# A change to a kernel

A Trainium2 kernel in raw Bass. Each change is traced through the code before it is run; then its result is given, and at the end why.

## The inputs

From the reference program:

~~~python
kernel_name = 'mk_flamingo_gated_d4_seqx_r8_1d4021'
~~~

The reference program's inputs, by name, type and shape:

~~~text
x: float32 [8, 256, 128]
ctx_1024: float32 [8, 256, 128]
mask_BxS2_if0: int32 [8, 256]
g_xattn: float32 [4]
g_ffn: float32 [4]
L0_ffn_ew: float32 [6, 3]
L0_ffn_act_w: float32 [6]
L0_ffn_We: float32 [20, 128, 128]
L0_ffn_be: float32 [20, 128]
L0_ffn_Wq: float32 [6, 128, 128]
L0_ffn_Wk: float32 [6, 128, 128]
L0_ffn_Wv: float32 [6, 128, 128]
L0_ffn_Wo: float32 [6, 128, 128]
L0_ffn_ln_g: float32 [128]
L0_ffn_ln_b: float32 [128]
L1_xattn_ln_gamma: float32 [128]
L1_xattn_ln_beta: float32 [128]
L1_xattn_w_q: float32 [128, 1024]
L1_xattn_w_kv: float32 [128, 2048]
L1_xattn_w_out: float32 [1024, 128]
L1_xattn_b_out: float32 [128]
L1_xattn_gate: float32 [1]
L1_ffn_clip_x: float32 [1]
L1_ffn_clip_down: float32 [1]
L1_ffn_w_gate: float32 [352, 128]
L1_ffn_w_up: float32 [352, 128]
L1_ffn_w_down: float32 [128, 352]
L2_xattn_W: float32 [128, 128]
L2_xattn_b: float32 [128]
L2_ffn_w1: float32 [512, 128]
L2_ffn_b1: float32 [512]
L2_ffn_w2: float32 [128, 512]
L2_ffn_b2: float32 [128]
L3_xattn_Wq: float32 [128, 128]
L3_xattn_bq: float32 [128]
L3_xattn_Wk: float32 [128, 128]
L3_xattn_bk: float32 [128]
L3_xattn_Wv: float32 [128, 128]
L3_xattn_bv: float32 [128]
L3_xattn_Wo: float32 [128, 128]
L3_xattn_bo: float32 [128]
L3_ffn_r1_w: float32 [64, 134]
L3_ffn_r1_b: float32 [64]
L3_ffn_r2_w: float32 [32, 64]
L3_ffn_w_up: float32 [32, 512, 128]
L3_ffn_w_down: float32 [32, 128, 256]
L3_ffn_a_up: float32 [16, 256, 128]
L3_ffn_a_down: float32 [16, 128, 128]
~~~

## The kernel

This version passes the check below. Parts that the changes do not touch are left out, as marked.

~~~python
from contextlib import ExitStack
import numpy as np
import concourse.bass as bass
from concourse import mybir
from concourse.alu_op_type import AluOpType as ALU
STAGES = 8
F32 = mybir.dt.float32
BF16 = mybir.dt.bfloat16
U32 = mybir.dt.uint32
I32 = mybir.dt.int32
ACT = mybir.ActivationFunctionType
AX = mybir.AxisListType.X
RMAX = bass.bass_isa.ReduceOp.max
ds = bass.ds
P = 128
B, S, D = 8, 256, 128
NT = B * S // P
# ... lines 18 to 20 left out
Q_SLOTS = ((0, 3), (3, 2), (5, 1))
class Heads:
# ... lines 23 to 28 stand in the diff
        self.pad = PARTS * dh
        self.top = self.pad + 1
        self.end = self.pad + 3
# ... lines 32 to 48 stand in the diff
        def sb(name, shape, dt=F32, scope=ctx):
            return scope.enter_context(nc.sbuf_tensor(name, shape, dt))
        sems = {}
        def sem(name):
            if name not in sems:
                sems[name] = ctx.enter_context(nc.semaphore(name))
            return sems[name]
        bank = [ctx.enter_context(nc.psum_tensor(f"bank{i}", [P, 512], F32)) for i in range(8)]
        bank16 = [b[:, :].bitcast(BF16) for b in bank]
        ident = sb("ident", [P, P])
# ... lines 59 to 62 left out
        ones = sb("ones", [P, P])
        gates = sb("gates", [P, 8])
# ... lines 65 to 71 stand in the diff
        QT = sb("QT", [P, 8, S], BF16)
        KT = sb("KT", [P, 2, 8, S], BF16)
        QpT = sb("QpT", [P, 8, S], BF16)
        Pt = sb("Pt", [P, 4, 512])
        Mx = sb("Mx", [P, 2, 16])
        Rden = sb("Rden", [P, 2, 16])
        rest = sb("rest", [P, 2 * S])
        st1 = sb("st1", [P, 256])
        st2 = sb("st2", [P, 256])
        st3 = sb("st3", [P, 256])
        stage_done = sem("stage_done")
        dma_in = sem("dma_in")
        dma_out = sem("dma_out")
        full = {"A": sem("full_act"), "D": sem("full_dve")}
        evac = {"A": sem("evac_act"), "D": sem("evac_dve")}
        ln_ask, ln_answer = sem("ln_ask"), sem("ln_answer")
        dve_chain, act_chain, pool_chain = sem("dve_chain"), sem("act_chain"), sem("pool_chain")
        q_split, k_split = sem("q_split"), sem("k_split")
        tpA_full, tpA_free = sem("tpA_full"), sem("tpA_free")
# ... lines 91 to 96 stand in the diff
                self.eng, self.chain = eng, chain
                self.links = 0
# ... lines 99 to 105 left out
            def link(self, ins):
                self.links += 1
                ins.then_inc(self.chain, 1)
                self.eng.wait_ge(self.chain, self.links)
            def barrier(self):
                self.barriers += 1
                self.eng.drain().then_inc(stage_done, 1)
# ... lines 113 to 132 left out
                self.eng.wait_ge(full[me], self.emptied[me])
                return j % 8
# ... lines 135 to 141 stand in the diff
            r, t = st3[:, 0:n], st2[:, 0:n]
            v.link(d.reciprocal(r, st2[:, 0:n]))
# ... lines 144 to 147 left out
        def rstd_act(a, n):
            a.eng.wait_ge(ln_ask, a.count("ln"))
            a.eng.activation(st2[:, 0:n], st2[:, 0:n], ACT.Sqrt).then_inc(ln_answer, 1)
        def bc(ap, shape):
            return ap.to_broadcast(shape)
        def ln_dve(v, src, dst, tmp, eps):
# ... lines 154 to 160 left out
            v.link(d.tensor_reduce(m, tmp, AX, ALU.add))
            rstd_dve(v, m, NT, eps, 1.0 / D)
            v.link(d.tensor_tensor(dst, dst, bc(st3[:, 0:NT].unsqueeze(2), sh), ALU.mult))
# ... lines 164 to 174 stand in the diff
        def att_pool(g, L, base, pad=None):
            e = g.eng
            H2 = 2 * L.H
            r = rest[:, :].rearrange("p (x h d) -> p x h d", x=2, d=L.dh)
            assert H2 * L.dh == S
            for n in range(B):
# ... lines 181 to 188 left out
                if n >= 2:
                    e.wait_ge(tpQ_full, 2 * (base["N"] + n - 1))
# ... lines 191 to 193 left out
                e.tensor_tensor(A[:, :, 5:6], rq, A[:, :, 3:4], ALU.subtract).then_inc(q_split, 1)
                if n >= 1:
                    e.wait_ge(tpA_full, 4 * (base["N"] + n))
# ... lines 197 to 200 left out
                if pad is not None:
                    Kp = Kst[:].rearrange("p t u (g c) -> p t (u g) c", g=L.per)[:, :, :, L.pad:L.pad + 1]
# ... lines 203 to 218 stand in the diff
                return slice(r0, r0 + n), h // L.per
            def transposes(src, b, done):
# ... lines 221 to 234 left out
            def scores_by_key(h, kt):
                rs, u = rows(h, L.end)
                o = bank[2 + h % 2]
                for t in range(2):
                    q0 = P if (L.causal and t == 1) else 0
                    last = pe.matmul(o[:, t * S:t * S + S - q0], kt[rs, u, t * P:(t + 1) * P],
                                     QpT[rs, u, q0:S], start=True, stop=not L.causal,
                                     skip_group_check=True)
                    if L.causal:
# ... lines 244 to 264 stand in the diff
                        pe.wait_ge(tpA_free, 4 * (Nb + s) + 3 + t)
                        transposes(Qst[:, par, t], 5 + t, tpQ_full)
                    pe.wait_ge(tpQ_free, 2 * (Nb + s + 1))
                for kind, h in L.order(a, b):
                    if kind == "B":
                        if h >= 2:
# ... lines 271 to 279 stand in the diff
                        if h == 2:
                            pe.wait_ge(k_split, Nb + s + 2)
                        if h >= 2:
# ... lines 283 to 301 stand in the diff
                        w = 3 * P if L.causal else 2 * S
                        act.activation(Pt[:, h % 4, 0:w], bank[2 + h % 2][:, 0:w], ACT.Exp,
                                       scale=L.scale).then_inc(exp_done, 1)
                    elif kind == "T":
                        act.wait_ge(tpA_full, 4 * (Nb + s + 1) + h + 1)
                        dst = QT if h < 2 else KT[:, 1 - par]
# ... lines 308 to 326 stand in the diff
                            d.tensor_reduce(Mx[:, 1, h:h + 1], bank[h % 2][:, S:2 * S], AX,
                                            ALU.max).then_inc(max_done, 1)
# ... lines 329 to 358 stand in the diff
            e = s.eng
            e.dma_start(X[:], x_rows).then_inc(dma_in, 16)
            e.dma_start(ident[:], T["c_ident"]).then_inc(dma_in, 16)
            e.dma_start(cmaskf[:], T["c_mask"].rearrange("a p k -> p a k")).then_inc(dma_in, 16)
            e.dma_start(bmean[:], T["c_bmean"]).then_inc(dma_in, 16)
            e.dma_start(gates[:, 0:4], T["g_xattn"].rearrange("(a n) -> a n", a=1).to_broadcast([P, 4])).then_inc(dma_in, 16)
            e.dma_start(gates[:, 4:8], T["g_ffn"].rearrange("(a n) -> a n", a=1).to_broadcast([P, 4])).then_inc(dma_in, 16)
# ... lines 366 to 389 left out
        L0 = attentions[0]
        def rotate(seat, src, dst, tmp):
            e = seat.eng
            for j in range(2):
                def part(ap, o):
                    return ap.rearrange("p (b j) (h d z) -> p b j h d z", j=2, h=16, z=2)[:, :, j, :, :, o]
                sh = [P, B, 16, 4]
# ... lines 397 to 403 stand in the diff
                seat.link(e.tensor_tensor(t2, xo, s, ALU.mult))
                e.tensor_tensor(ye, t1, t2, ALU.subtract)
# ... lines 406 to 408 left out
        def l0x_sp(s):
            e = s.eng
            e.dma_start(tA[:], T["x_heads"]).then_inc(dma_in, 16)
            e.dma_start(ctxS[:], T["ctx_heads"]).then_inc(dma_in, 16)
            e.dma_start(rope[:], T["c_rope"]).then_inc(dma_in, 16)
# ... lines 414 to 420 stand in the diff
            e.wait_ge(dma_out, 16 * s.count("out", 2 * B))
            e.dma_start(Qf[:], T["s_heads"].rearrange("b h s d -> (b h s d)").rearrange(
                "(t p c) -> p t c", p=P, c=D)).then_inc(dma_in, 16)
            s.count("in", 1)
# ... lines 425 to 431 stand in the diff
            g.barrier()
            att_pool(g, L0, bases[0])
            g.count("in", 1)
            g.barrier()
        def l0x_dve(v):
# ... lines 437 to 442 left out
            d.tensor_reduce(st1[:], xs, AX, ALU.add).then_inc(mean_ask, 1)
# ... lines 444 to 446 left out
            d.tensor_reduce(st1[:], sq, AX, ALU.add).then_inc(mean_ask, 1)
# ... lines 448 to 458 left out
        def l0x_pe(p):
            p.count("in", 3)
            for k in range(2):
                p.eng.wait_ge(mean_ask, k + 1)
                p.eng.matmul(bank[k][:, 0:256], bmean[:], st1[:], start=True, stop=True).then_inc(mean_full, 1)
# ... lines 464 to 504 left out
                return seat.eng.copy(o, b) if me == "A" else seat.eng.tensor_copy(o, b)
# ... lines 506 to 517 left out
                return seat.eng.copy(o, i) if me == "A" else seat.eng.tensor_copy(o, i)
# ... lines 519 to 541 left out
        def l0f_sp(s):
            e = s.eng
            for dst, src in ((We[:], T["L0_ffn_We"].rearrange("e i o -> i e o")),
# ... lines 545 to 553 left out
                e.dma_start(dst, src).then_inc(dma_in, 16)
# ... lines 555 to 558 left out
                s.barrier()
            s.barrier()
# ... lines 561 to 567 stand in the diff
                g.barrier()
                att_pool(g, L, bases[1 + c])
# ... lines 570 to 649 left out
        H1, DH1 = 16, 64
        s2 = ExitStack()
        xnT = sb("xnT", [P, B * S], scope=s2)
        w_q = sb("w_q", [P, H1 * DH1], scope=s2)
        w_kv = sb("w_kv", [P, 2 * H1 * DH1], scope=s2)
        w_out = sb("w_out", [P, 8, D], scope=s2)
# ... lines 656 to 663 stand in the diff
        NMT = sb("NMT", [32, S], BF16, scope=s2)
        gb = sb("gb", [P, 2], scope=s2)
        brow = sb("brow", [P, D], scope=s2)
        g1 = sb("g1", [P, 1], scope=s2)
        s2.close()
        Hb1, Nb1 = hb_, nb_
# ... lines 670 to 676 stand in the diff
        def order1(a, b):
            out = [("N", 0)] if b else []
            for j in range(8):
# ... lines 680 to 683 left out
                for i in range(2):
                    if b:
                        out.append(("B", 2 * j + i))
                    if a and j > 0:
                        out.append(("A", 2 * j - 2 + i))
            if b:
                out.append(("B", 16))
# ... lines 691 to 697 stand in the diff
            for dst, src in ((w_q[:], T["L1_xattn_w_q"]), (w_kv[:], T["L1_xattn_w_kv"]),
                             (w_out[:], T["L1_xattn_w_out"].rearrange("(c p) o -> p c o", p=P)),
# ... lines 700 to 703 left out
                e.dma_start(dst, src).then_inc(dma_in, 16)
# ... lines 705 to 711 left out
            s.barrier()
        def l1x_pool(g):
# ... lines 714 to 720 stand in the diff
        def l1x_pe(p):
# ... lines 722 to 726 left out
            def values(s, par, h):
# ... lines 728 to 741 stand in the diff
                    if kind == "N":
# ... lines 743 to 747 left out
                    elif kind == "P":
                        if i == 0:
                            pe.wait_ge(ctx_in[1 - par], 8 * s + (16 if par == 0 else 24))
                            pe.wait_ge(eo_free, s + 1) if not isinstance(s, int) or s >= 0 else None
# ... lines 752 to 758 stand in the diff
                    elif kind == "V":
                        if i == 0 and b:
                            pe.wait_ge(nm_free, s + 1)
                        if i > 0:
                            pe.wait_ge(vch_free, 4 * (s + 1) + i)
# ... lines 764 to 767 left out
                    elif kind == "A":
                        if i % 2 == 0:
                            pe.wait_ge(prep_dve, 8 * (s + 1) + i // 2 + 1)
                        if i >= 2 or not isinstance(s, int) or s >= 0:
                            pe.wait_ge(l1_max, H1 * (s + 1) + i - 1)
# ... lines 773 to 778 left out
                    elif kind == "B":
                        h = i
                        if h < H1:
                            if h == 0:
                                pe.wait_ge(nm_free, s + 1)
                            if h >= 2:
                                pe.wait_ge(l1_exp, H1 * s + h - 1)
                            r = slice(64 * (h % 2), 64 * (h % 2) + 64)
                            x = qk[r, par, h // 2]
                            for t in range(2):
                                o = bank[2 + h % 2][:, t * S:(t + 1) * S]
                                pe.matmul(o, x[:, S + t * P:S + (t + 1) * P], x[:, 0:S], start=True, stop=False,
                                          skip_group_check=True)
                                last = pe.matmul(o, Esel[:, h, :], NMT[:, :], start=False, stop=True,
                                                 skip_group_check=True)
                            last.then_inc(l1_st, 1)
# ... lines 795 to 823 stand in the diff
            rstd_act(a, NT)
# ... lines 825 to 829 left out
            def step(s, par, na, nb):
                for kind, i in order1(na, nb):
                    if kind == "P":
                        act.wait_ge(prep_full, 8 * (s + 1) + i + 1)
                        act.copy(qk[:, 1 - par, i, :], bank[5][:, :]).then_inc(prep_act, 1)
# ... lines 835 to 853 stand in the diff
            ln_dve(v, X[:], Qf[:], O[:], 1e-5)
            ln_dve(v, Qf[:], Qf[:], O[:], 1e-5)
# ... lines 856 to 858 left out
            v.link(d.tensor_tensor(g1[:], g1[:], gates[:, 1:2], ALU.mult))
            v.link(d.tensor_scalar(brow[:], brow[:], g1[:, 0:1], None, ALU.mult))
            v.link(d.tensor_tensor(X[:], X[:], bc(brow[:].unsqueeze(1), [P, NT, D]), ALU.add))
# ... lines 862 to 875 stand in the diff
                        d.wait_ge(nm_full, s + 1)
                        d.tensor_copy(NMT[:, :], bank16[6][0:32, 0:S]).then_inc(nm_free, 1)
                    elif kind == "P":
                        d.wait_ge(prep_act, 8 * (s + 1) + i + 1)
                        d.tensor_copy(qkb[:, i % 2, :], qk[:, 1 - par, i, :]).then_inc(prep_dve, 1)
                    elif kind == "A":
                        d.wait_ge(l1_sm, H1 * (s + 1) + i + 1)
                        d.tensor_reduce(Mx[:, :, i], bank[i % 2][:, :].rearrange("p (t k) -> p t k", t=2),
                                        AX, ALU.max).then_inc(l1_max, 1)
                    elif kind == "M":
                        d.wait_ge(l1_max, H1 * (s + 2))
                        d.tensor_scalar(NM[:, :, 0, :], Mx[:, :, 0:H1], -1.0, None, ALU.mult).then_inc(nmax_in, 1)
                        d.wait_ge(nmax_in, 2 * (s + 1) + 1)
                        d.scalar_tensor_tensor(out=NM[:, :, 1, :], in0=Mx[:, :, 0:H1], scalar=-1.0,
                                               in1=NM[:, :, 0, :], op0=ALU.mult,
# ... lines 891 to 903 stand in the diff
                self.gated, self.fb, self.names, self.gate = gated, fb, names, gate
# ... lines 905 to 933 left out
        all_ask, all_done = sem("all_ask"), sem("all_done")
        def ffn_sp(s, Q, lay):
            e = s.eng
            for dst, src in lay:
                e.dma_start(dst, src).then_inc(dma_in, 16)
# ... lines 939 to 972 left out
        def everywhere(v, k):
            v.eng.drain().then_inc(all_ask, 1)
            v.eng.wait_ge(all_done, v.count("all"))
        def ffn_dve(v, Q):
            d = v.eng
            fb, F, nw = Q.fb, Q.F, Q.nw
            lo, hi = (-128.0, 127.0) if Q.gated else (0.0, 255.0)
            top = {"apply_absolute_value": Q.gated}
# ... lines 981 to 1062 left out
            cp = seat.eng.copy if me == "A" else seat.eng.tensor_copy
# ... lines 1064 to 1073 left out
        def ffn_pe(p, Q):
# ... lines 1075 to 1103 left out
            for i in range(1 if Q.gated else 2):
                last = pe.matmul(b[:, i * P:(i + 1) * P], ones[:, :], diag[:, i], start=True, stop=True,
                                 skip_group_check=True)
            if Q.gated:
                last = pe.matmul(b[:, P:2 * P], ones[:, :], diag[:, 0], start=True, stop=True,
                                 skip_group_check=True)
# ... lines 1110 to 1160 left out
        def x_sp(s, k):
            for dst, src in x_loads(k):
                s.eng.dma_start(dst, src).then_inc(dma_in, 16)
            s.count("in", len(x_loads(k)))
            for _ in range(3):
                s.barrier()
# ... lines 1167 to 1178 stand in the diff
            g.barrier()
            g.barrier()
        def x_pe(p, k):
            loaded(p, len(x_loads(k)))
            if k == 3:
                p.eng.wait_ge(ln_ready, 1)
# ... lines 1185 to 1194 left out
        def x_act(a, k):
# ... lines 1196 to 1202 left out
            att_act(a, attentions[5 + k], bases[5 + k])
            a.barrier()
# ... lines 1205 to 1211 stand in the diff
            ln_dve(v, X[:], Qf[:], O[:], 1e-5)
            loaded(v, len(x_loads(k)))
            if k == 3:
                d.drain().then_inc(ln_ready, 1)
                empty(v, "D", put_plain(v, "D", ocol))
                def biased(dst, i):
                    def put(c, b):
                        n = D // L.dh
                        if i == 2:
                            o = v_view(L)[:, 4 * c:4 * c + 4, :, 0:L.dh]
                            r = bx[:, i].rearrange("p (h d) -> p h d", d=L.dh).unsqueeze(1)
                            return d.tensor_tensor(o, b.rearrange("p (t h d) -> p t h d", t=4, d=L.dh),
                                                   bc(r, [P, 4, n, L.dh]), ALU.add)
                        return d.tensor_tensor(dst[:, 4 * c:4 * c + 4, :], b.rearrange("p (t c) -> p t c", t=4),
# ... lines 1226 to 1231 stand in the diff
            v.link(d.tensor_tensor(X[:], X[:], bc(bx[:, 3].unsqueeze(1), [P, NT, D]), ALU.add))
            v.barrier()
# ... lines 1234 to 1242 left out
        E, G, CAP, HID = 32, 16, 80, 64
        assert CAP == int(1.25 * B * S / E)
        NTOK = B * S
        s5 = ExitStack()
# ... lines 1247 to 1249 left out
        hr = sb("hr", [HID, NTOK], scope=s5)
        r1 = sb("r1", [P, HID], scope=s5)
# ... lines 1252 to 1258 stand in the diff
        i8 = sb("i8", [P, NT, 8], U32, scope=s5)
        i2 = sb("i2", [P, 2, NT], scope=s5)
# ... lines 1261 to 1280 left out
        m_xt_full, m_xt_free = sem("m_xt_full"), sem("m_xt_free")
        m_up_full, m_sil, m_h = sem("m_up_full"), sem("m_sil"), sem("m_h")
        m_y_full, m_yb, m_sel, m_comb = sem("m_y_full"), sem("m_yb"), sem("m_sel"), sem("m_comb")
        m_w = [sem("m_w_even"), sem("m_w_odd")]
        m_g = [sem(f"m_gathered{i}") for i in range(4)]
        m_chain = sem("m_chain")
        xg_out = sem("xg_out")
        def moe_loads():
# ... lines 1289 to 1295 stand in the diff
                e.dma_start(dst, src).then_inc(dma_in, 16)
            s.count("in", 6)
            def load_group(g, par):
                for dst, src in ((Wup[:, par], T["L3_upT"][ds(g, 1)].rearrange("a p e j -> p (a e) j")),
# ... lines 1300 to 1303 left out
                    e.dma_start(dst, src).then_inc(m_w[par], 16)
# ... lines 1305 to 1331 left out
        def moe_pe(p):
# ... lines 1333 to 1366 left out
            def front(e, u, par):
# ... lines 1368 to 1373 left out
                pe.transpose(bank[4][:, 0:CAP], xg[:, u, 0:D], ident[0:CAP, 0:CAP]).then_inc(m_xt_full, 1)
                pe.wait_ge(m_xt_free, e + 1)
                o = bank[5 + q]
                for k in range(6):
                    w = (Wup[:, par, q, k * P:(k + 1) * P] if k < 2 else Aup[:, par, 0:P] if k == 2 else
                         Wup[:, par, q, (k - 1) * P:k * P] if k < 5 else Aup[:, par, P:2 * P])
                    last = pe.matmul(o[:, k * CAP:(k + 1) * CAP], w, xeT[:, q, :], start=True, stop=True,
                                     skip_group_check=True)
# ... lines 1382 to 1400 left out
            def step(e, u, par, first=False, end=False):
                down(e, u, par)
                if not end:
                    front(e + 1, (u + 1) % 4, ((u + 1) % 4) // 2)
                combine(e, u, first, end)
# ... lines 1406 to 1416 left out
        def moe_act(a):
            act = a.eng
            rstd_act(a, NT)
            act.wait_ge(ln_ask, a.count("ln"))
# ... lines 1421 to 1424 left out
            for c, w in enumerate("ADAD"):
                b = a.take(w, "A")
                if b is not None:
                    act.copy(stT[0:7, c * 512:(c + 1) * 512], bank[b][0:7, :]).then_inc(evac["A"], 1)
# ... lines 1429 to 1432 left out
            act.wait_ge(ln_ask, a.count("ln"))
            act.activation(pr[:], pr[:], ACT.Exp).then_inc(ln_answer, 1)
            a.barrier()
            for c, w in enumerate("ADAD"):
                b = a.take(w, "A")
                if b is not None:
                    act.copy(sc[:, 0, c * 512:(c + 1) * 512], bank[b][0:E, :]).then_inc(evac["A"], 1)
# ... lines 1440 to 1442 left out
            def front(e, u):
# ... lines 1444 to 1447 left out
                act.copy(xeT[:, q, :], bank[4][:, 0:CAP]).then_inc(m_xt_free, 1)
# ... lines 1449 to 1461 left out
        def moe_dve(v):
# ... lines 1463 to 1475 left out
            d.drain().then_inc(ln_ask, 1)
# ... lines 1477 to 1505 left out
            d.tensor_tensor(pr[:], lg, bc(m.unsqueeze(2), she), ALU.subtract).then_inc(evac["D"], 1)
            v.settle()
            d.drain().then_inc(ln_ask, 1)
# ... lines 1509 to 1531 left out
            for c, w in enumerate("ADAD"):
                b = v.take(w, "D")
                if b is not None:
                    d.tensor_copy(sc[:, 0, c * 512:(c + 1) * 512], bank[b][0:E, :]).then_inc(evac["D"], 1)
# ... lines 1536 to 1565 left out
            def back(e, u):
                q = u % 2
                d.wait_ge(m_g[u], 4 * (e - u) + 16)
                d.tensor_tensor(wsl[:, q:q + 1], xg[:, u, D:D + 1], slot[:, 0, ds(e, 1)], ALU.mult).then_inc(m_yb, 1)
# ... lines 1570 to 1579 left out
                d.tensor_tensor(z, y, yb[:, q, 0], ALU.subtract).then_inc(m_chain, 1)
# ... lines 1581 to 1583 left out
                d.tensor_tensor(yb[:, q, 2], z, yb[:, q, 1], ALU.subtract).then_inc(m_yb, 1)
            def step(e, u, end=False):
                back(e, u)
                if not end:
                    front(e + 1, (u + 1) % 4)
                    choose(e + 1, (u + 1) % 4)
# ... lines 1590 to 1598 left out
            d.wait_ge(m_comb, E)
# ... lines 1600 to 1609 left out
        def finish_sp(s):
            s.eng.dma_start(out.rearrange("b (t p) c -> p (b t) c", p=P), X[:]).then_inc(dma_out, 16)
# ... lines 1612 to 1756 left out
    arrays, T = {}, {}
    for name, a in laid.items():
        arrays[f"in_{name}"] = a
        T[name] = nc.dram_tensor(f"in_{name}", a.shape, _mybir.dt.from_np(a.dtype), kind="ExternalInput").ap()
# ... lines 1761 to 1766 left out
~~~

## The check

Each version is built for the chip and then run in the instruction-level simulator with its race detector on. The run must end, and the outputs must be finite and agree with the reference within bounds. A version can fail by a data race, a semaphore race, a deadlock, NaN or inf, wrong values, a read of memory that it has not written, or a refusal by the build. The simulator fills memory that was never written with NaN and refuses most reads of bytes that still belong to an earlier tile.

## Change 1, to the kernel above

~~~diff
--- before.py
+++ after.py
@@ -23,6 +23,7 @@
     def __init__(self, dh, causal):
         self.dh, self.causal = dh, causal
         self.H = D // dh
+        self.halves = self.H // 8
         self.units = 8
         self.per = self.H // self.units
         self.cols = P // self.per
@@ -32,17 +33,34 @@
         self.scale = float(dh) ** -0.5
     def order(self, a, b):
         H = self.H
-        if not a:
-            return [("B", h) for h in range(H)]
+        out = []
         if not b:
             return [("T", k) for k in range(4)] + [("A", h) for h in range(H)]
-        out = [("B", h) for h in range(H // 2)] + [("T", 0), ("T", 1), ("B", H // 2), ("T", 2), ("T", 3)]
-        nxt = H // 2 + 1
-        for h in range(H):
-            out.append(("A", h))
-            if h % 2 == 1 and nxt < H:
-                out.append(("B", nxt))
-                nxt += 1
+        def batch(h):
+            out.append(("B", h))
+            if h == 8:
+                out.append(("O", 0))
+            if h == 9:
+                out.append(("R", 0))
+        if a:
+            for h in range(H // 2):
+                batch(h)
+            out.extend([("T", 0), ("T", 1)])
+            batch(H // 2)
+            out.extend([("T", 2), ("T", 3)])
+            nxt = H // 2 + 1
+            for h in range(H):
+                out.append(("A", h))
+                if h % 2 == 1 and nxt < H:
+                    batch(nxt)
+                    nxt += 1
+                    if nxt == H:
+                        out.append(("O", H // 8 - 1))
+        else:
+            for h in range(H):
+                batch(h)
+            out.append(("O", H // 8 - 1))
+        out.append(("R", H // 8 - 1))
         return out
 def flamingo(nc, T, out):
     with ExitStack() as ctx:
@@ -65,7 +83,8 @@
         X = sb("X", [P, NT, D])
         Qf = sb("Qf", [P, NT, D])
         Kf = sb("Kf", [P, NT, D])
-        V = sb("V", [P, NT * 144])
+        V = sb("V", [P, NT * 16 * 32])
+        OT = sb("OT", [P, 2, S])
         O = sb("O", [P, NT, D])
         Qst = sb("Qst", [P, 2, 2, 8, P], BF16)
         Kst = sb("Kst", [P, 2, 8, P], BF16)
@@ -91,6 +110,7 @@
         tpQ_full, tpQ_free = sem("tpQ_full"), sem("tpQ_free")
         sm_full, max_done, max_in = sem("sm_full"), sem("max_done"), sem("max_in")
         st_full, exp_done, pv_done, norm_done = sem("st_full"), sem("exp_done"), sem("pv_done"), sem("norm_done")
+        ot_free, rt_full = sem("ot_free"), sem("rt_full")
         mean_ask, mean_full = sem("mean_ask"), sem("mean_full")
         class Seat:
             def __init__(self, eng, chain=None):
@@ -135,7 +155,6 @@
         def rstd_dve(v, var, n, eps, scale):
             d = v.eng
             v.link(d.tensor_scalar(var, var, scale, eps, ALU.mult, ALU.add))
-            d.sem_inc(ln_ask, 1) if False else None
             v.link(d.tensor_copy(st2[:, 0:n], var))
             d.drain().then_inc(ln_ask, 1)
             d.wait_ge(ln_answer, v.count("ln"))
@@ -164,11 +183,13 @@
         def stack(ap, L):
             return ap.rearrange("p t u (g c) -> p (t u g) c", g=L.per)
         def v_view(L):
-            return V[:, 0:NT * L.H * (L.dh + 1)].rearrange("p (t h e) -> p t h e", t=NT, e=L.dh + 1)
+            return V[:, 0:NT * L.H * 32].rearrange("p (t h e) -> p t h e", t=NT, e=32)
         def stack_fill(g, L, pad_bias=None):
             e = g.eng
             g.link(e.memset(Qst[:], 0.0))
             g.link(e.memset(Kst[:], 0.0))
+            g.link(e.memset(V[:, 0:NT * L.H * 32], 0.0))
+            g.link(e.memset(v_view(L)[:, :, :, L.dh:L.dh + 1], 1.0))
             for t in range(2):
                 g.link(e.memset(stack(Qst[:, t], L)[:, :, L.pad:L.pad + 1], 1.0))
             g.link(e.memset(stack(Kst[:], L)[:, :, L.top:L.end], 1.0))
@@ -203,16 +224,12 @@
                     g.link(e.tensor_copy(Kp, bc(pad[:, 2 * n:2 * n + 2].unsqueeze(2).unsqueeze(3),
                                                 [P, 2, L.H, 1])))
                 e.tensor_tensor(C[:, :, 2:3], rk, C[:, :, 1:2], ALU.subtract).then_inc(k_split, 1)
-        def att_steps(eng, step):
-            step(-1, 1, True, False)
-            with eng.Fori(0, (B - 2) // 2) as i:
-                step(2 * i, 0, True, True)
-                step(2 * i + 1, 1, True, True)
-            step(B - 2, 0, True, True)
-            step(B - 1, 1, False, True)
+        def att_steps(step):
+            for s in range(-1, B):
+                step(s, s % 2, s + 1 < B, s >= 0)
         def att_pe(p, L, base):
             pe = p.eng
-            H, Nb, Hb = L.H, base["N"], base["H"]
+            H, Nb, Hb, Ub = L.H, base["N"], base["H"], base["U"]
             Va = v_view(L)
             def rows(h, n):
                 r0 = (h % L.per) * L.cols
@@ -244,21 +261,20 @@
                         last = pe.matmul(o[:, t * S:t * S + P], identb[:, :], cmask[:, 1, :],
                                          start=False, stop=True, skip_group_check=True)
                 last.then_inc(st_full, 1)
-            def values(s, par, h, vt):
+            def values(s, h):
                 pe.wait_ge(exp_done, Hb + H * s + h + 1)
-                o = bank[4 if par == 0 else 7]
-                e1 = L.dh + 1
-                for t in range(2):
-                    c = (t * H + h) * e1
-                    ks = [0] if (L.causal and t == 0) else [0, 1]
-                    for k in ks:
-                        q0 = k * S + t * P - (P if (L.causal and k == 1) else 0)
-                        last = pe.matmul(o[:, c:c + e1], Pt[:, h % 4, q0:q0 + P], vt(k, h),
-                                         start=(k == 0), stop=(k == ks[-1]), skip_group_check=True)
+                u = Ub + L.halves * s + h // 8
+                if h % 8 == 0 and u > 0:
+                    pe.wait_ge(ot_free, u)
+                r = slice(32 * (h % 4), 32 * (h % 4) + 32)
+                c = S * (h % 8 // 4)
+                for k in range(2):
+                    q0 = P if (L.causal and k == 1) else 0
+                    last = pe.matmul(bank[4][r, c + q0:c + S], Va[:, 2 * s + k, h, :],
+                                     Pt[:, h % 4, k * S:k * S + S - q0], start=(k == 0), stop=(k == 1),
+                                     skip_group_check=True)
                 last.then_inc(pv_done, 1)
             def step(s, par, a, b):
-                def vt(k, h):
-                    return Va[:, ds(2 * s + k, 1), h, :].rearrange("p a e -> p (a e)")
                 if b:
                     pe.wait_ge(max_in, 2 * (Nb + s + 1))
                     for t in range(2):
@@ -271,9 +287,19 @@
                             pe.wait_ge(exp_done, Hb + H * s + h - 1)
                         scores_by_key(h, KT[:, par])
                         if h >= 1:
-                            values(s, par, h - 1, vt)
+                            values(s, h - 1)
                         if h == H - 1:
-                            values(s, par, h, vt)
+                            values(s, h)
+                    elif kind == "R":
+                        u = Ub + L.halves * s + h
+                        pe.wait_ge(ot_free, u + 1)
+                        if u > 0:
+                            pe.wait_ge(norm_done, 2 * u)
+                        for t in range(2):
+                            for k in range(2):
+                                last = pe.transpose(bank[7][:, (2 * t + k) * P:(2 * t + k + 1) * P],
+                                                    OT[:, k, t * P:(t + 1) * P], ident[:, :])
+                        last.then_inc(rt_full, 1)
                     elif kind == "T":
                         if h == 0:
                             pe.wait_ge(q_split, Nb + s + 2)
@@ -283,19 +309,22 @@
                             pe.wait_ge(tpA_free, 4 * (Nb + s + 1) + h - 1)
                         src = Qst[:, 1 - par, h] if h < 2 else Kst[:, h - 2]
                         transposes(src, 5 + h % 2, tpA_full)
-                    else:
+                    elif kind == "A":
                         if h == 0:
                             pe.wait_ge(tpA_free, 4 * (Nb + s + 2))
                         if h >= 2 or not isinstance(s, int) or s >= 0:
                             pe.wait_ge(max_done, Hb + H * (s + 1) + h - 1)
                         scores_by_query(h, KT[:, 1 - par])
-            att_steps(pe, step)
+            att_steps(step)
         def att_act(a, L, base):
             act = a.eng
-            H, Nb, Hb = L.H, base["N"], base["H"]
+            H, Nb, Hb, Ub = L.H, base["N"], base["H"], base["U"]
             def step(s, par, na, nb):
                 for kind, h in L.order(na, nb):
-                    if kind == "B":
+                    if kind == "O":
+                        act.wait_ge(pv_done, Hb + H * s + 8 * (h + 1))
+                        act.copy(OT[:].rearrange("p k q -> p (k q)"), bank[4][:, :]).then_inc(ot_free, 1)
+                    elif kind == "B":
                         act.wait_ge(st_full, Hb + H * s + h + 1)
                         if h >= 4:
                             act.wait_ge(pv_done, Hb + H * s + h - 3)
@@ -308,19 +337,19 @@
                         t = h % 2
                         act.copy(dst[:, :, t * P:(t + 1) * P],
                                  bank16[5 + t].rearrange("p (u q) -> p u q", u=8)).then_inc(tpA_free, 1)
-            att_steps(act, step)
+            att_steps(step)
         def att_dve(v, L, base):
             d = v.eng
-            H, Nb, Hb = L.H, base["N"], base["H"]
+            H, Nb, Hb, Ub = L.H, base["N"], base["H"], base["U"]
             def step(s, par, na, nb):
                 if nb:
                     for t in range(2):
                         d.wait_ge(tpQ_full, 2 * (Nb + s) + t + 1)
                         d.tensor_copy(QpT[:, :, t * P:(t + 1) * P],
                                       bank16[5 + t].rearrange("p (u q) -> p u q", u=8)).then_inc(tpQ_free, 1)
-                if na:
-                    n = s + 1
-                    for h in range(H):
+                n = s + 1
+                for kind, h in L.order(na, nb):
+                    if kind == "A":
                         d.wait_ge(sm_full, Hb + H * n + h + 1)
                         if L.causal:
                             d.tensor_reduce(Mx[:, 0, h:h + 1], bank[h % 2][:, 0:P], AX, ALU.max)
@@ -329,30 +358,32 @@
                         else:
                             d.tensor_reduce(Mx[:, :, h], bank[h % 2][:, :].rearrange("p (t k) -> p t k", t=2),
                                             AX, ALU.max).then_inc(max_done, 1)
-                    d.wait_ge(max_done, Hb + H * (n + 1))
-                    St = Qst[:, 1 - par].rearrange("p t u (g c) -> p t (u g) c", g=L.per)
-                    m = Mx[:, :, 0:H].unsqueeze(3)
-                    d.tensor_scalar(St[:, :, :, L.top:L.top + 1], m, -1.0, None, ALU.mult).then_inc(max_in, 1)
-                    d.wait_ge(max_in, 2 * (Nb + n) + 1)
-                    d.scalar_tensor_tensor(out=St[:, :, :, L.top + 1:L.end], in0=m, scalar=-1.0,
-                                           in1=St[:, :, :, L.top:L.top + 1], op0=ALU.mult,
-                                           op1=ALU.subtract).then_inc(max_in, 1)
-                if nb:
-                    d.wait_ge(pv_done, Hb + H * (s + 1))
-                    o = bank[4 if par == 0 else 7][:, 0:2 * H * (L.dh + 1)].rearrange(
-                        "p (x e) -> p x e", e=L.dh + 1)
-                    R = Rden[:, :, 0:H] if H == 16 else Rden[:, 0, 0:2 * H].unsqueeze(1)
-                    Rx = Rden[:, :, :].rearrange("p t h -> p (t h)")[:, 0:2 * H].unsqueeze(2)
-                    d.reciprocal(Rx, o[:, :, L.dh:L.dh + 1]).then_inc(norm_done, 1)
-                    d.wait_ge(norm_done, 2 * (Nb + s) + 1)
-                    d.tensor_tensor(O[:, ds(2 * s, 2), :].rearrange("p t (h d) -> p (t h) d", d=L.dh),
-                                    o[:, :, 0:L.dh], bc(Rx, [P, 2 * H, L.dh]), ALU.mult).then_inc(norm_done, 1)
-            att_steps(d, step)
+                    if kind == "A" and h == H - 1:
+                        d.wait_ge(max_done, Hb + H * (n + 1))
+                        St = Qst[:, 1 - par].rearrange("p t u (g c) -> p t (u g) c", g=L.per)
+                        m = Mx[:, :, 0:H].unsqueeze(3)
+                        d.tensor_scalar(St[:, :, :, L.top:L.top + 1], m, -1.0, None,
+                                        ALU.mult).then_inc(max_in, 1)
+                        d.wait_ge(max_in, 2 * (Nb + n) + 1)
+                        d.scalar_tensor_tensor(out=St[:, :, :, L.top + 1:L.end], in0=m, scalar=-1.0,
+                                               in1=St[:, :, :, L.top:L.top + 1], op0=ALU.mult,
+                                               op1=ALU.subtract).then_inc(max_in, 1)
+                    if kind == "R":
+                        u = Ub + L.halves * s + h
+                        d.wait_ge(rt_full, u + 1)
+                        o = bank[7][:, :].rearrange("p (t x e) -> p t x e", t=2, e=32)
+                        R = Rden[:, :, 0:8].unsqueeze(3)
+                        d.reciprocal(R, o[:, :, :, L.dh:L.dh + 1]).then_inc(norm_done, 1)
+                        d.wait_ge(norm_done, 2 * u + 1)
+                        y = O[:, 2 * s:2 * s + 2, 8 * L.dh * h:8 * L.dh * (h + 1)]
+                        d.tensor_tensor(y.rearrange("p t (x d) -> p t x d", d=L.dh), o[:, :, :, 0:L.dh],
+                                        bc(R, [P, 2, 8, L.dh]), ALU.mult).then_inc(norm_done, 1)
+            att_steps(step)
         attentions = [Heads(8, True)] + [Heads(16, False)] * 6 + [Heads(8, True), Heads(8, False)]
-        bases, nb_, hb_ = [], 0, 0
+        bases, nb_, hb_, ub_ = [], 0, 0, 0
         for L in attentions:
-            bases.append({"N": nb_, "H": hb_})
-            nb_, hb_ = nb_ + B, hb_ + B * L.H
+            bases.append({"N": nb_, "H": hb_, "U": ub_})
+            nb_, hb_, ub_ = nb_ + B, hb_ + B * L.H, ub_ + B * L.halves
         x_rows = T["x"].rearrange("b (t p) c -> p (b t) c", p=P)
         N_IN = 6
         def setup_sp(s):
@@ -397,7 +428,6 @@
                 xe, xo, ye, yo = part(src, 0), part(src, 1), part(dst, 0), part(dst, 1)
                 c = bc(rope[:, 0, j, :].unsqueeze(1).unsqueeze(1), sh)
                 s = bc(rope[:, 1, j, :].unsqueeze(1).unsqueeze(1), sh)
-                t1 = tmp[:, 0:4, :].rearrange("p a (g b h d) -> p (a g b) h d", b=2, h=16, g=1)
                 t1 = tmp[:, 0:4, :].rearrange("p (a) (y h d) -> p (a y) h d", h=16, d=4)
                 t2 = tmp[:, 4:8, :].rearrange("p (a) (y h d) -> p (a y) h d", h=16, d=4)
                 e.tensor_tensor(t1, xe, c, ALU.mult)
@@ -414,7 +444,7 @@
             s.count("in", 3)
             s.barrier()
             for b in range(B):
-                e.wait_ge(norm_done, 2 * (bases[0]["N"] + b + 1))
+                e.wait_ge(norm_done, 2 * L0.halves * (b + 1))
                 for j in range(2):
                     e.dma_start(T["s_heads"][b, :, j * P:(j + 1) * P, :].rearrange("h r d -> r h d"),
                                 O[:, 2 * b + j, :].rearrange("p (h d) -> p h d", d=8)).then_inc(dma_out, 16)
@@ -425,7 +455,6 @@
             s.barrier()
         def l0x_pool(g):
             stack_fill(g, L0)
-            g.link(g.eng.memset(v_view(L0)[:, :, :, 8:9], 1.0))
             loaded(g, 3)
             g.link(g.eng.tensor_copy(v_view(L0)[:, :, :, 0:8], ctxS[:].rearrange("p t (h d) -> p t h d", d=8)))
             rotate(g, ctxS[:], Kf[:], tB[:])
@@ -561,7 +590,6 @@
         def l0f_pool(g):
             L = attentions[1]
             stack_fill(g, L)
-            g.link(g.eng.memset(v_view(L)[:, :, :, L.dh:L.dh + 1], 1.0))
             g.count("in", 10)
             g.barrier()
             for c in range(6):
@@ -656,8 +684,7 @@
         ctxb = sb("ctxb", [P, 2, S], scope=s2)
         qk = sb("qk", [P, 2, 8, 2 * S], scope=s2)
         qkb = sb("qkb", [P, 2, 2 * S], BF16, scope=s2)
-        Vb = sb("Vb", [P, 2, 2, H1, DH1 + 1], scope=s2)
-        An = sb("An", [P, 2, H1 * DH1], scope=s2)
+        Vb = V[:, :].rearrange("p (a k h e) -> p a k h e", a=2, k=2, h=H1)
         AnT = sb("AnT", [P, 8, S], scope=s2)
         Esel = sb("Esel", [32, H1, P], BF16, scope=s2)
         NM = sb("NM", [P, 2, 2, H1], BF16, scope=s2)
@@ -670,7 +697,7 @@
         assert Nb1 == 9 * B
         prep_full, prep_act, prep_dve = sem("prep_full"), sem("prep_act"), sem("prep_dve")
         vch_full, vch_free, nm_full, nm_free = sem("vch_full"), sem("vch_free"), sem("nm_full"), sem("nm_free")
-        eT_full, eT_free, eo_full, eo_free = sem("eT_full"), sem("eT_free"), sem("eo_full"), sem("eo_free")
+        eo_full, eo_free = sem("eo_full"), sem("eo_free")
         ctx_in = [sem("ctx_in_even"), sem("ctx_in_odd")]
         nmax_in, pair_done = sem("nmax_in"), sem("pair_done")
         l1_sm, l1_max, l1_st, l1_exp, l1_pv = sem("l1_sm"), sem("l1_max"), sem("l1_st"), sem("l1_exp"), sem("l1_pv")
@@ -691,7 +718,7 @@
             if a:
                 out += [("A", 14), ("A", 15), ("M", 0)]
             if b:
-                out += [("E", k) for k in range(5)]
+                out.append(("E", 0))
             return out
         def l1x_sp(s):
             e = s.eng
@@ -714,7 +741,7 @@
             i32 = ident[0:32, 0:16].unsqueeze(2)
             j32 = ident[0:32, 16:32].unsqueeze(2)
             g.link(g.eng.tensor_tensor(Esel[:], bc(i32, [32, H1, P]), bc(j32, [32, H1, P]), ALU.add))
-            g.link(g.eng.memset(Vb[:, :, :, :, DH1:DH1 + 1].rearrange("p a b h e -> p (a b h) e"), 1.0))
+            g.link(g.eng.memset(V[:, :], 1.0))
             g.count("in", 7)
             g.barrier()
             g.barrier()
@@ -728,14 +755,11 @@
                 j = h // 2
                 pe.wait_ge(l1_exp, H1 * s + h + 1)
                 if h % 2 == 0 and j >= 2:
-                    pe.wait_ge(pair_done, 2 * (8 * s + j - 1))
-                o = bank[4 if j % 2 == 0 else 7]
-                for t in range(2):
-                    c = (2 * t + h % 2) * (DH1 + 1)
-                    for k in range(2):
-                        last = pe.matmul(o[:, c:c + DH1 + 1], Pt[:, h % 4, k * S + t * P:k * S + (t + 1) * P],
-                                         Vb[:, par, k, h, :], start=(k == 0), stop=(k == 1),
-                                         skip_group_check=True)
+                    pe.wait_ge(pair_done, 4 * (8 * s + j - 1))
+                o = bank[4 if j % 2 == 0 else 7][:, S * (h % 2):S * (h % 2) + S]
+                for k in range(2):
+                    last = pe.matmul(o, Vb[:, par, k, h, :], Pt[:, h % 4, k * S:(k + 1) * S],
+                                     start=(k == 0), stop=(k == 1), skip_group_check=True)
                 last.then_inc(l1_pv, 1)
             def step(s, par, a, b):
                 for kind, i in order1(a, b):
@@ -752,7 +776,7 @@
                         else:
                             pe.wait_ge(prep_act, 8 * (s + 1) + i)
                             pe.wait_ge(prep_dve, 8 * (s + 1) + i)
-                        pe.matmul(bank[5][:, 0:S], w_q[:, i * P:(i + 1) * P], xnT[:, ds((s + 1) * S, S)],
+                        pe.matmul(bank[5][:, 0:S], w_q[:, i * P:(i + 1) * P], xnT[:, (s + 1) * S:(s + 2) * S],
                                   start=True, stop=True, skip_group_check=True)
                         pe.matmul(bank[5][:, S:2 * S], w_kv[:, i * P:(i + 1) * P], ctxb[:, 1 - par],
                                   start=True, stop=True, skip_group_check=True).then_inc(prep_full, 1)
@@ -795,29 +819,16 @@
                         if h >= 1:
                             values(s, par, h - 1)
                     elif kind == "E":
-                        if i == 0:
-                            pe.wait_ge(pair_done, 16 * (s + 1))
-                            if a:
-                                pe.wait_ge(prep_act, 8 * (s + 2))
-                                pe.wait_ge(prep_dve, 8 * (s + 2))
-                                pe.wait_ge(vch_free, 4 * (s + 2))
-                        if i < 4:
-                            if i >= 2:
-                                pe.wait_ge(eT_free, 4 * s + i - 1)
-                            for k in range(4):
-                                c, t = 2 * i + k // 2, k % 2
-                                last = pe.transpose(bank[5 + i % 2][:, k * P:(k + 1) * P],
-                                                    An[:, t, c * P:(c + 1) * P], ident[:, :])
-                            last.then_inc(eT_full, 1)
-                        else:
-                            pe.wait_ge(eT_free, 4 * (s + 1))
-                            for t in range(2):
-                                for c in range(8):
-                                    last = pe.matmul(bank[5][:, t * P:(t + 1) * P],
-                                                     AnT[:, c, t * P:(t + 1) * P], w_out[:, c, :],
-                                                     start=(c == 0), stop=(c == 7), skip_group_check=True)
-                            last.then_inc(eo_full, 1)
-            att_steps(pe, step)
+                        pe.wait_ge(pair_done, 32 * (s + 1))
+                        if a:
+                            pe.wait_ge(prep_act, 8 * (s + 2))
+                        for t in range(2):
+                            for c in range(8):
+                                last = pe.matmul(bank[5][:, t * P:(t + 1) * P],
+                                                 AnT[:, c, t * P:(t + 1) * P], w_out[:, c, :],
+                                                 start=(c == 0), stop=(c == 7), skip_group_check=True)
+                        last.then_inc(eo_full, 1)
+            att_steps(step)
             p.barrier()
         def l1x_act(a):
             act = a.eng
@@ -835,19 +846,16 @@
                     elif kind == "V":
                         act.wait_ge(vch_full, 4 * (s + 1) + i + 1)
                         t, c = i // 2, i % 2
-                        act.copy(Vb[:, 1 - par, t, 8 * c:8 * c + 8, 0:DH1],
-                                 bank[6][:, :].rearrange("p (h d) -> p h d", d=DH1)).then_inc(vch_free, 1)
+                        dst = Vb[:, 1 - par, t, 8 * c:8 * c + 8, :].rearrange("p h e -> p (h e)")
+                        act.copy(dst.rearrange("p (q z d) -> p q z d", z=4, d=DH1)[:, :, 0:4:3, :],
+                                 bank[6][:, :].rearrange("p (q z d) -> p q z d", z=2, d=DH1)).then_inc(vch_free, 1)
                     elif kind == "B" and i < H1:
                         act.wait_ge(l1_st, H1 * s + i + 1)
                         if i >= 4:
                             act.wait_ge(l1_pv, H1 * s + i - 3)
                         act.activation(Pt[:, i % 4, :], bank[2 + i % 2][:, :], ACT.Exp,
                                        scale=float(DH1) ** -0.5).then_inc(l1_exp, 1)
-                    elif kind == "E" and i < 4:
-                        act.wait_ge(eT_full, 4 * s + i + 1)
-                        act.copy(AnT[:, 2 * i:2 * i + 2, :],
-                                 bank[5 + i % 2][:, :].rearrange("p (c q) -> p c q", c=2)).then_inc(eT_free, 1)
-            att_steps(act, step)
+            att_steps(step)
             a.barrier()
         def l1x_dve(v):
             d = v.eng
@@ -862,14 +870,16 @@
             d.drain().then_inc(eo_free, 1)
             def norm(s, j):
                 d.wait_ge(l1_pv, H1 * s + 2 * j + 2)
-                o = bank[4 if j % 2 == 0 else 7][:, 0:4 * (DH1 + 1)].rearrange("p (x e) -> p x e", e=DH1 + 1)
-                R = Rden[:, 0, 4 * (j % 2):4 * (j % 2) + 4].unsqueeze(2)
-                d.reciprocal(R, o[:, :, DH1:DH1 + 1]).then_inc(pair_done, 1)
-                d.wait_ge(pair_done, 2 * (8 * s + j) + 1)
-                d.tensor_tensor(An[:, :, j * P:(j + 1) * P].rearrange("p t (h e) -> p t h e", h=2),
-                                o[:, :, 0:DH1].rearrange("p (t h) e -> p t h e", t=2),
-                                bc(R.rearrange("p (t h) e -> p t h e", t=2), [P, 2, 2, DH1]),
-                                ALU.mult).then_inc(pair_done, 1)
+                o = bank[4 if j % 2 == 0 else 7]
+                lo, hi = slice(0, 64), slice(64, P)
+                n0 = 4 * (8 * s + j)
+                if n0:
+                    d.wait_ge(pair_done, n0)
+                d.reciprocal(st1[lo, :], o[hi, 0:S]).then_inc(pair_done, 1)
+                d.reciprocal(st1[hi, :], o[lo, S:2 * S]).then_inc(pair_done, 1)
+                d.wait_ge(pair_done, n0 + 2)
+                d.tensor_tensor(AnT[lo, j, :], o[lo, 0:S], st1[lo, :], ALU.mult).then_inc(pair_done, 1)
+                d.tensor_tensor(AnT[hi, j, :], o[hi, S:2 * S], st1[hi, :], ALU.mult).then_inc(pair_done, 1)
             def step(s, par, na, nb):
                 for kind, i in order1(na, nb):
                     if kind == "N":
@@ -891,13 +901,13 @@
                                                op1=ALU.subtract).then_inc(nmax_in, 1)
                     elif kind == "B" and i >= 2 and i % 2 == 0:
                         norm(s, i // 2 - 1)
-                    elif kind == "E" and i == 4:
+                    elif kind == "E":
                         d.wait_ge(eo_full, s + 1)
-                        d.scalar_tensor_tensor(out=X[:, ds(2 * s, 2), :],
+                        d.scalar_tensor_tensor(out=X[:, 2 * s:2 * s + 2, :],
                                                in0=bank[5][:, 0:S].rearrange("p (t c) -> p t c", t=2),
-                                               scalar=g1[:, 0:1], in1=X[:, ds(2 * s, 2), :],
+                                               scalar=g1[:, 0:1], in1=X[:, 2 * s:2 * s + 2, :],
                                                op0=ALU.mult, op1=ALU.add).then_inc(eo_free, 1)
-            att_steps(d, step)
+            att_steps(step)
             v.barrier()
         class Quant:
             def __init__(self, gated, fb, names, gate):
@@ -1167,12 +1177,12 @@
         def x_pool(g, k):
             L = attentions[5 + k]
             stack_fill(g, L)
-            g.link(g.eng.memset(v_view(L)[:, :, :, L.dh:L.dh + 1], 1.0))
             if k == 2:
                 loaded(g, 4)
                 g.link(g.eng.tensor_copy(v_view(L)[:, :, :, 0:L.dh], Kf[:].rearrange("p t (h d) -> p t h d", d=L.dh)))
                 g.link(g.eng.tensor_scalar(padf[:], padi[:], 1.0, MASKED, ALU.is_equal, ALU.mult))
             else:
+                g.eng.drain().then_inc(v_blank, 1)
                 g.count("in", 9)
             g.barrier()
             att_pool(g, L, bases[5 + k], padf if k == 2 else None)
@@ -1205,7 +1215,7 @@
             empty(a, "A", put_plain(a, "A", ocol))
             empty(a, "A", None, who="DDDD")
             a.barrier()
-        ln_ready = sem("ln_ready")
+        ln_ready, v_blank = sem("ln_ready"), sem("v_blank")
         def x_dve(v, k):
             d = v.eng
             L = attentions[5 + k]
@@ -1226,6 +1236,8 @@
                                                bc(bx[:, i].unsqueeze(1), [P, 4, D]), ALU.add)
                     return put
                 for i, dst in enumerate((Qf, Kf, V)):
+                    if i == 2:
+                        d.wait_ge(v_blank, 1)
                     empty(v, "D", biased(dst, i), who="DDDD")
             g = gates[:, k:k + 1]
             v.link(d.tensor_scalar(bx[:, 3], bx[:, 3], g, None, ALU.mult))
@@ -1252,7 +1264,7 @@
         r1s = sb("r1s", [8, HID], scope=s5)
         r2 = sb("r2", [HID, E], scope=s5)
         iotaE = sb("iotaE", [P, E], scope=s5)
-        iotaT = sb("iotaT", [P, NTOK], scope=s5)
+        iotaT = V[:, 0:NTOK]
         pr = sb("pr", [P, NT, E], scope=s5)
         hit = sb("hit", [P, 2, NT, E], scope=s5)
         t8 = sb("t8", [P, NT, 8], scope=s5)
@@ -1289,7 +1301,7 @@
             return [(r1[:], T["L3_r1T"][0:D]), (r1s[0:6], T["L3_r1T"][D:D + 6]),
                     (r1s[6:7], T["L3_ffn_r1_b"].rearrange("(a n) -> a n", a=1)), (r2[:], T["L3_r2T"]),
                     (iotaE[:], T["c_iota"][:, 0:E].to_broadcast([P, E])),
-                    (iotaT[:], T["c_iota"].to_broadcast([P, NTOK]))]
+                    (iotaT, T["c_iota"].to_broadcast([P, NTOK]))]
         def moe_sp(s):
             e = s.eng
             for dst, src in moe_loads():
~~~

### Trace

1. Hunks in order.
 - `Heads`: adds `halves`; `order` now emits "O" and "R" events.
 - Buffers: `V` grows from 2304 to 8192 floats per partition; `OT` [P,2,256] is new. New semaphores are `ot_free` and `rt_full`.
 - `v_view` stride becomes 32; `stack_fill` now blanks `V` and sets the ones column.
 - `att_steps` is unrolled in Python.
 - `att_pe`: `values` writes bank 4 transposed; "R" transposes `OT` into bank 7.
 - `att_act`: "O" copies bank 4 to `OT`.
 - `att_dve`: follows `order`; "R" normalises from bank 7.
 - `bases` gains "U"; `l0x_sp` waits on a new `norm_done` count.
 - Layer 1: `Vb` aliases `V`; `An` and the eT semaphores go; `norm` writes `AnT` directly.
 - `x_pool`/`x_dve`: `v_blank`. MoE: `iotaT` aliases `V`. Dead lines are removed.

2. `order`, H=16, a and b true: B0..B7, T0, T1, B8, O0, T2, T3, A0, A1, B9, R0, A2, A3, B10, ..., A12, A13, B15, O1, A14, A15, R1. For H=8: B0..B3, T0, T1, B4, T2, T3, A0, A1, B5, ..., A4, A5, B7, O0, A6, A7, R0. With a false, O and R still come in sequence. With b false there are only T and A. `h == 8` never occurs for H=8, so O0 is not doubled.

3. Values layout. Head h writes partitions 32*(h%4)..+32 and columns 256*(h%8//4)..+256. Eight heads cover all 128 x 512 of bank 4. The stationary operand `Va[:, 2*s+k, h, :]` is [128,32], the moving one [128,256] or [128,128]. Causal k=1 uses q0=128, writes columns 128..255 and reads `Pt[..., 256:384]`, where `scores_by_key` placed the t=1 block. k=0 with `start=True` covers all 256 columns first, so accumulation is sound. Head h+4 clears the bits of the same bank and quadrant, but head h is already complete. The Trainium skill's PSUM page says only bits are cleared, not data. Output starts 0/32/64/96 are the column tiles its TensorE page lists. Legal as far as the text goes.

4. Can PE overwrite bank 4 before ACT copies it? `pe.wait_ge(ot_free, u)` runs at h%8==0. Trips for H=16, Ub=0: s=0 h=0 gives u=0, no wait; h=8 gives u=1, needing O0; s=1 h=0 gives u=2, needing both copies. ACT waits for `pv_done` 8, then 16, then 24. Each copy has exactly its eight heads. Closed by those two waits.

5. Can ACT overwrite `OT` while PE still transposes from it? ACT has no wait on `rt_full`. O1 waits for `pv_done` 16, from values(15), issued in B15 after R0. The next step's O0 waits for values(7) of that step, after R1. For H=8 the next O0 follows the next step's values, after R0. The TensorE page says matmuls start and complete in program order, so the increment implies that the transposes have read.

6. Bank 7 and `Rden`. PE waits `norm_done, 2*u` before R; DVE waits `rt_full, u + 1`, then increments twice. u=0: no wait, then counts 1, 2. u=1: PE waits 2. u=95 is the last: PE waits 190, final 192. The reciprocal of u+1 cannot overtake the multiply of u, because `rt_full` u+2 depends on `norm_done`. The multiply waits 2*u+1. Transpose columns (2t+k)*128 with 4 heads of 32 match the view (t, x, e), x=4k+g. The output slice is 64 wide for dh=8 and 128 for dh=16.

7. Deadlock between engines? PE reaches B9 needing `ot_free` u: ACT did O0 after B8, and O0 needs values(7), issued in PE's B8. T2 and T3 follow on both. DVE does A0, A1, R0, A2 in the same order as PE, so max_done waits are met. The max pair after A15 precedes R1 on DVE, and the next PE step's `max_in` wait follows R1. In the last step (s=7) ACT runs B15, O1; PE R1 then has its copy. No cycle.

8. Unrolling: s=-1 gives par `-1 % 2 == 1`, s=0..7 alternate 0,1: the former parities. `s + 1 < B` is false only for s=7.

9. Who writes `V`? `stack_fill` zeroes it and sets column dh to 1.0, linked. In l0x and x k=2 the data copy is on the same linked Pool chain. In x k=3 DVE writes the data before the barrier: a blanking afterwards would erase it. `d.wait_ge(v_blank, 1)` at i==2 answers `g.eng.drain().then_inc(v_blank, 1)`; Pool needs nothing from DVE to reach it. In l0f the fill is before the first of two barriers; the lines that write `V` there are left out, so their place cannot be checked.

10. `l0x_sp` waits 2*2*(b+1)=4(b+1): two units per batch, two increments each. U base is 0 there. b=7 waits 32, the total. Correct.

11. Layer 1 `Vb`: 2*2*16*128=8192, all of `V`. All is set to 1.0; ACT writes z=0 and z=3 of each head pair. So even heads hold data in 0..63 and ones in 64..127; odd heads the reverse. The full memset now overlaps ACT's bytes. Pool does two barriers after it; ACT's printed code has one after `att_steps` and none within it, so matching barrier counts place the other earlier.

12. `norm`: even columns 0:256 hold data in lo, sums in hi; odd ones the reverse. `st1[lo]` takes `o[hi, 0:S]`, `st1[hi]` takes `o[lo, S:2*S]`. In and out start partitions differ (64 against 0), each 64 lanes; the skill gives no ban, and its model records input and output quadrants separately. Multiplies have one PSUM input each. Counts: n0=0, +4 per pair; PE at j=2, s=0 waits 4, norm 0 complete. E waits 32*(s+1). `AnT` row order p within chunk j is head 2j then 2j+1, as `w_out`'s "(c p)" wants.

13. E dropped waits on `prep_dve` and `vch_free`. E now writes only bank 5. Bank 5 is read by ACT's prep copy, covered by `prep_act, 8 * (s + 2)`; DVE's P reads `qk`, and V uses bank 6. `AnT` reuse: DVE's next norm follows its own `eo_full` wait. Closed.

14. MoE: `iotaT = V[:, 0:NTOK]`, 2048 of 8192 columns, loaded by DMA after x_sp's three barriers, the second of which follows attention. PE no longer reads `V`.

15. Space: `V` and `OT` add 23552+2048=25600 bytes. Layer 1 frees 16640+8192=24832, net +768. MoE frees 8192, net +17408. Totals of the scopes are not printed, so no sum.

16. Weighing: no fault follows from the printed lines. The riskiest access is ACT's overwrite of `OT` without a wait on `rt_full`; `act.wait_ge(pv_done, Hb + H * s + 8 * (h + 1))` closes it through PE order. The remaining risks are the left-out l0f writes of `V`, space, and the builder's view of output partition 96. The forecast is a pass.

Verdict before the run: it passes the check (chance of passing: 72 in 100).

### Result

The version passed the check.

## Why change 1 passed

A near version failed with a data race:

~~~text
RaceCondition: Single-core race (core 0)
WRITE(V) without proper synchronization with prior op WRITE(V) which is Pool instruction #640, but this WRITE is only synchronized with Pool instructions through #637.
Prior Instruction I-1542 :  PL Memset wait:S[pool_chain]>=431 out=[dt.float32@V_set:[[8192, 128], [1, 8192]]] mode=Const constant=0  update:S[pool_chain]++1
Current Instruction I-6208 : DVE TensorTensor wait:S[full_dve]>=161 out=[dt.float32@V_set:[[8192, 128], [32, 64], [1, 8]]] in=[dt.float32@bank2_set:[[512, 128], [1, 512]], dt.float32@bx_set+256:[[512, 128], [0, 4], [1, 128]]] op=AluOpType.add  update:S[evac_dve]++1
~~~

From that version to this one:

~~~diff
--- before.py
+++ after.py
@@ -1183,4 +1183,5 @@
                 g.link(g.eng.tensor_scalar(padf[:], padi[:], 1.0, MASKED, ALU.is_equal, ALU.mult))
             else:
+                g.eng.drain().then_inc(v_blank, 1)
                 g.count("in", 9)
             g.barrier()
@@ -1215,5 +1216,5 @@
             empty(a, "A", None, who="DDDD")
             a.barrier()
-        ln_ready = sem("ln_ready")
+        ln_ready, v_blank = sem("ln_ready"), sem("v_blank")
         def x_dve(v, k):
             d = v.eng
@@ -1236,4 +1237,6 @@
                     return put
                 for i, dst in enumerate((Qf, Kf, V)):
+                    if i == 2:
+                        d.wait_ge(v_blank, 1)
                     empty(v, "D", biased(dst, i), who="DDDD")
             g = gates[:, k:k + 1]
~~~

The change makes Pool blank `V` in `stack_fill`, all of it where `L.H` is 16, as it is for `k == 3`: `g.link(e.memset(V[:, 0:NT * L.H * 32], 0.0))`. When `k == 3`, Vector fills the value columns itself, through `biased(dst, i)` with `i == 2`, in the same phase and before either engine passes its barrier. The old fill wrote only the ones column, which that tensor_tensor does not touch; the new blanking covers the bytes it writes.

What orders the two is `g.eng.drain().then_inc(v_blank, 1)`, placed after the fill, and `d.wait_ge(v_blank, 1)`, placed before the `V` pass only. Pool needs nothing from Vector to reach that drain, so the wait ends.

The near version lacks exactly these lines. Its message pairs the Pool Memset I-1542, constant 0 over all 8192 columns of `V`, with the Vector TensorTensor I-6208, which writes `V` with step 32 in runs of 8 from `bank2` plus `bx`. Vector was synchronized only through Pool instruction #637, while the memset is #640. The wait `full_dve` >= 161 concerns the PSUM bank, not Pool. The rule is the message's: two writes of the same bytes need an ordering. On a chip (not run), a late blanking could erase the values.

The trace in hindsight. The forecast was right. Step 9 decided it: it named the blanking, the Vector write and the `v_blank` pair, which is the near version's race. The last step nevertheless named `OT` as the riskiest access; the near run points to `V`.

Step 11 is true in "Pool does two barriers after it; ACT's printed code has one after `att_steps` and none within it", but it places ACT's other barrier only by inference, since ACT's opening lines are left out.

Step 9's l0f remark, step 11's ordering, step 14's placement of the MoE load and step 15's unsummed space rested on left-out lines or a guess. The build and the simulator pass settle those, and the build accepted output partition 96; the pass settles nothing about the chip.

To carry over. When a fill is widened from one column to a whole buffer, look for every other engine that writes that buffer in the same phase, and check that a wait orders the fill before those writes.
